# Reordering of the work around the second half's combined value-output projection: cross-bias columns, feature transposes, the combined cross query-key product, and one Pool weight split

A Trainium2 kernel in raw Bass, reviewed for correctness before it was run.

## The reference

~~~python
import numpy as np
import jax
import jax.numpy as jnp
def _softmax(x, axis=-1):
    return jax.nn.softmax(x, axis=axis)
def _gelu(x):
    return jax.nn.gelu(x, approximate=True)
def _silu(x):
    return jax.nn.silu(x)
def _sigmoid(x):
    return jax.nn.sigmoid(x)
def _layernorm(x, axis=-1, eps=1e-05):
    m = jnp.mean(x, axis=axis, keepdims=True)
    v = jnp.var(x, axis=axis, keepdims=True)
    return (x - m) / jnp.sqrt(v + eps)
def _scatter_add(tgt, idx, src, axis=0):
    return tgt.at[idx].add(src)
def _segment_sum(src, seg, n):
    return jax.ops.segment_sum(src, seg, n)
kernel_name = 'mk_xattn_ffn_d1_seqx_r2_d8ec2c'
def setup_inputs(seed: int=0):
    np.random.seed(seed)
    _w = jnp.asarray
    def _rec_inputs():
        import jax
        import jax.numpy as jnp
        _rk = jax.random.key(seed)
        x = 7.22e-05 + 1 * jax.random.normal(jax.random.fold_in(_rk, 1), (8, 100, 512), jnp.float32)
        _lenS = 100 - jax.random.randint(jax.random.fold_in(_rk, 7), (8,), 0, max(1, 100 // 4) + 1, jnp.int32)
        _lenS2 = 722 - jax.random.randint(jax.random.fold_in(_rk, 8), (8,), 0, max(1, 722 // 4) + 1, jnp.int32)
        _ctx_1024P = jax.random.normal(jax.random.fold_in(_rk, 11), (8, 16, 512), jnp.float32)
        _ctx_1024c = jax.random.dirichlet(jax.random.fold_in(_rk, 511), 0.3 * jnp.ones((16,), jnp.float32), (8, 722))
        _ctx_1024t = jnp.einsum('bsk,bkd->bsd', _ctx_1024c, _ctx_1024P)
        _ctx_1024t = _ctx_1024t * jax.lax.rsqrt(jnp.mean(jnp.square(_ctx_1024t)) + 1e-12) * 0.953939
        ctx_1024 = 4.13588e-05 + 0.999923 * (_ctx_1024t + 0.3 * jax.random.normal(jax.random.fold_in(_rk, 611), (8, 722, 512), jnp.float32))
        return (x, ctx_1024)
    x, ctx_1024 = _rec_inputs()
    def _L0_xattn_setup():
        import jax, jax.numpy as jnp
        import numpy as np
        D = 512
        DKQ = 512
        DV = 512
        FF = 2048
        B, T, M = (4, 1024, 1024)
        EPS = 1e-05
        def _ln(x, g, b):
            mu = jnp.mean(x, axis=-1, keepdims=True)
            var = jnp.var(x, axis=-1, keepdims=True)
            return (x - mu) * jax.lax.rsqrt(var + EPS) * g + b
        key = jax.random.key(seed)
        ks = jax.random.split(key, 20)
        s = lambda fan: 1.0 / np.sqrt(fan)
        return {'tgt': jax.random.normal(ks[0], (B, T, D), jnp.float32), 'memory': jax.random.normal(ks[1], (B, M, D), jnp.float32), 'in_proj_w': jax.random.normal(ks[2], (3 * D, D), jnp.float32) * s(D), 'in_proj_b': jnp.zeros((3 * D,), jnp.float32), 'out_proj_w': jax.random.normal(ks[3], (D, D), jnp.float32) * s(D), 'out_proj_b': jnp.zeros((D,), jnp.float32), 'wq': jax.random.normal(ks[4], (DKQ, D), jnp.float32) * s(D), 'bq': jnp.zeros((DKQ,), jnp.float32), 'wk': jax.random.normal(ks[5], (DKQ, D), jnp.float32) * s(D), 'bk': jnp.zeros((DKQ,), jnp.float32), 'wv': jax.random.normal(ks[6], (DV, D), jnp.float32) * s(D), 'bv': jnp.zeros((DV,), jnp.float32), 'w1': jax.random.normal(ks[7], (FF, D), jnp.float32) * s(D), 'b1': jnp.zeros((FF,), jnp.float32), 'w2': jax.random.normal(ks[8], (D, FF), jnp.float32) * s(FF), 'b2': jnp.zeros((D,), jnp.float32), 'g1': jnp.ones((D,), jnp.float32), 'be1': jnp.zeros((D,), jnp.float32), 'g2': jnp.ones((D,), jnp.float32), 'be2': jnp.zeros((D,), jnp.float32), 'g3': jnp.ones((D,), jnp.float32), 'be3': jnp.zeros((D,), jnp.float32)}
    _L0_xattn_all = _L0_xattn_setup()
    _L0_xattn_in = {k: v for k, v in _L0_xattn_all.items() if k in ('in_proj_w', 'in_proj_b', 'out_proj_w', 'out_proj_b', 'wq', 'bq', 'wk', 'bk', 'wv', 'bv', 'w1', 'b1', 'w2', 'b2', 'g1', 'be1', 'g2', 'be2', 'g3', 'be3')}
    del _L0_xattn_all
    def _L0_ffn_setup():
        import jax, jax.numpy as jnp
        import numpy as np
        B, T, D = (1, 1024, 512)
        E, DFF = (8, 2048)
        def _gating(logits):
            S, num_e = logits.shape
            gates = jax.nn.softmax(logits.astype(jnp.float32), axis=1)
            idx1 = jnp.argmax(gates, axis=1)
            mask1 = jax.nn.one_hot(idx1, num_e, dtype=jnp.int32)
            logits_ex1 = jnp.where(mask1.astype(bool), -jnp.inf, logits)
            idx2 = jnp.argmax(logits_ex1, axis=1)
            mask2 = jax.nn.one_hot(idx2, num_e, dtype=jnp.int32)
            loc1 = jnp.cumsum(mask1, axis=0) - 1
            loc2 = jnp.cumsum(mask2, axis=0) - 1 + jnp.sum(mask1, axis=0, keepdims=True)
            loc1_s = jnp.sum(loc1 * mask1, axis=1)
            loc2_s = jnp.sum(loc2 * mask2, axis=1)
            g1 = jnp.sum(gates * mask1, axis=1)
            g2 = jnp.sum(gates * mask2, axis=1)
            denom = jnp.maximum(g1 + g2, jnp.finfo(jnp.float32).eps)
            g1, g2 = (g1 / denom, g2 / denom)
            cap = S
            loc1_sc = jax.nn.one_hot(loc1_s, cap, dtype=jnp.float32)
            loc2_sc = jax.nn.one_hot(loc2_s, cap, dtype=jnp.float32)
            combine = (g1[:, None] * mask1)[:, :, None] * loc1_sc[:, None, :] + (g2[:, None] * mask2)[:, :, None] * loc2_sc[:, None, :]
            dispatch_mask = combine != 0
            return (combine.astype(logits.dtype), dispatch_mask)
        key = jax.random.key(seed)
        k1, k2, k3, k4 = jax.random.split(key, 4)
        x = jax.random.normal(k1, (B, T, D), dtype=jnp.float32)
        Wg = jax.random.normal(k2, (D, E), dtype=jnp.float32) * (1.0 / np.sqrt(D))
        w1 = jax.random.normal(k3, (D, DFF), dtype=jnp.float32) * (1.0 / np.sqrt(D))
        w2 = jax.random.normal(k4, (DFF, D), dtype=jnp.float32) * (1.0 / np.sqrt(DFF))
        return {'x': x, 'Wg': Wg, 'w1': w1, 'w2': w2}
    _L0_ffn_all = _L0_ffn_setup()
    _L0_ffn_in = {k: v for k, v in _L0_ffn_all.items() if k in ('Wg', 'w1', 'w2')}
    del _L0_ffn_all
    return {'x': x, 'ctx_1024': ctx_1024, 'L0_xattn_in_proj_w': _L0_xattn_in['in_proj_w'], 'L0_xattn_in_proj_b': _L0_xattn_in['in_proj_b'], 'L0_xattn_out_proj_w': _L0_xattn_in['out_proj_w'], 'L0_xattn_out_proj_b': _L0_xattn_in['out_proj_b'], 'L0_xattn_wq': _L0_xattn_in['wq'], 'L0_xattn_bq': _L0_xattn_in['bq'], 'L0_xattn_wk': _L0_xattn_in['wk'], 'L0_xattn_bk': _L0_xattn_in['bk'], 'L0_xattn_wv': _L0_xattn_in['wv'], 'L0_xattn_bv': _L0_xattn_in['bv'], 'L0_xattn_w1': _L0_xattn_in['w1'], 'L0_xattn_b1': _L0_xattn_in['b1'], 'L0_xattn_w2': _L0_xattn_in['w2'], 'L0_xattn_b2': _L0_xattn_in['b2'], 'L0_xattn_g1': _L0_xattn_in['g1'], 'L0_xattn_be1': _L0_xattn_in['be1'], 'L0_xattn_g2': _L0_xattn_in['g2'], 'L0_xattn_be2': _L0_xattn_in['be2'], 'L0_xattn_g3': _L0_xattn_in['g3'], 'L0_xattn_be3': _L0_xattn_in['be3'], 'L0_ffn_Wg': _L0_ffn_in['Wg'], 'L0_ffn_w1': _L0_ffn_in['w1'], 'L0_ffn_w2': _L0_ffn_in['w2']}
def reference(x, ctx_1024, L0_xattn_in_proj_w, L0_xattn_in_proj_b, L0_xattn_out_proj_w, L0_xattn_out_proj_b, L0_xattn_wq, L0_xattn_bq, L0_xattn_wk, L0_xattn_bk, L0_xattn_wv, L0_xattn_bv, L0_xattn_w1, L0_xattn_b1, L0_xattn_w2, L0_xattn_b2, L0_xattn_g1, L0_xattn_be1, L0_xattn_g2, L0_xattn_be2, L0_xattn_g3, L0_xattn_be3, L0_ffn_Wg, L0_ffn_w1, L0_ffn_w2):
    import jax
    import jax.numpy as jnp
    def _L0_xattn_ref(tgt, memory, in_proj_w, in_proj_b, out_proj_w, out_proj_b, wq, bq, wk, bk, wv, bv, w1, b1, w2, b2, g1, be1, g2, be2, g3, be3):
        import jax, jax.numpy as jnp
        import numpy as np
        D = 512
        DKQ = 512
        DV = 512
        FF = 2048
        B, T, M = (4, 1024, 1024)
        EPS = 1e-05
        def _ln(x, g, b):
            mu = jnp.mean(x, axis=-1, keepdims=True)
            var = jnp.var(x, axis=-1, keepdims=True)
            return (x - mu) * jax.lax.rsqrt(var + EPS) * g + b
        q = tgt @ in_proj_w[:D].T + in_proj_b[:D]
        k = tgt @ in_proj_w[D:2 * D].T + in_proj_b[D:2 * D]
        v = tgt @ in_proj_w[2 * D:].T + in_proj_b[2 * D:]
        scores = jnp.einsum('btd,bsd->bts', q, k) / jnp.sqrt(jnp.float32(D))
        attn = jax.nn.softmax(scores, axis=-1)
        sa = jnp.einsum('bts,bsd->btd', attn, v) @ out_proj_w.T + out_proj_b
        x = _ln(tgt + sa, g1, be1)
        q1 = x @ wq.T + bq
        k2 = memory @ wk.T + bk
        v2 = memory @ wv.T + bv
        cscores = jnp.einsum('btd,bmd->btm', q1, k2) / jnp.sqrt(jnp.float32(DKQ))
        ca = jnp.einsum('btm,bmd->btd', jax.nn.softmax(cscores, axis=-1), v2)
        x = _ln(x + ca, g2, be2)
        ff = jax.nn.relu(x @ w1.T + b1) @ w2.T + b2
        return _ln(x + ff, g3, be3)
    def _L0_ffn_ref(x, Wg, w1, w2):
        import jax, jax.numpy as jnp
        import numpy as np
        B, T, D = (1, 1024, 512)
        E, DFF = (8, 2048)
        def _gating(logits):
            S, num_e = logits.shape
            gates = jax.nn.softmax(logits.astype(jnp.float32), axis=1)
            idx1 = jnp.argmax(gates, axis=1)
            mask1 = jax.nn.one_hot(idx1, num_e, dtype=jnp.int32)
            logits_ex1 = jnp.where(mask1.astype(bool), -jnp.inf, logits)
            idx2 = jnp.argmax(logits_ex1, axis=1)
            mask2 = jax.nn.one_hot(idx2, num_e, dtype=jnp.int32)
            loc1 = jnp.cumsum(mask1, axis=0) - 1
            loc2 = jnp.cumsum(mask2, axis=0) - 1 + jnp.sum(mask1, axis=0, keepdims=True)
            loc1_s = jnp.sum(loc1 * mask1, axis=1)
            loc2_s = jnp.sum(loc2 * mask2, axis=1)
            g1 = jnp.sum(gates * mask1, axis=1)
            g2 = jnp.sum(gates * mask2, axis=1)
            denom = jnp.maximum(g1 + g2, jnp.finfo(jnp.float32).eps)
            g1, g2 = (g1 / denom, g2 / denom)
            cap = S
            loc1_sc = jax.nn.one_hot(loc1_s, cap, dtype=jnp.float32)
            loc2_sc = jax.nn.one_hot(loc2_s, cap, dtype=jnp.float32)
            combine = (g1[:, None] * mask1)[:, :, None] * loc1_sc[:, None, :] + (g2[:, None] * mask2)[:, :, None] * loc2_sc[:, None, :]
            dispatch_mask = combine != 0
            return (combine.astype(logits.dtype), dispatch_mask)
        d_model = x.shape[2]
        xs = x.reshape(-1, d_model)
        logits = xs @ Wg
        combine, dispatch_mask = _gating(logits)
        dispatched = jnp.einsum('sec,sm->ecm', dispatch_mask.astype(jnp.float32), xs)
        expert_out = jax.nn.relu(dispatched @ w1) @ w2
        out = jnp.einsum('sec,ecm->sm', combine, expert_out)
        return out.reshape(x.shape)
    x = x + _L0_xattn_ref(_layernorm(x, axis=-1), ctx_1024, L0_xattn_in_proj_w, L0_xattn_in_proj_b, L0_xattn_out_proj_w, L0_xattn_out_proj_b, L0_xattn_wq, L0_xattn_bq, L0_xattn_wk, L0_xattn_bk, L0_xattn_wv, L0_xattn_bv, L0_xattn_w1, L0_xattn_b1, L0_xattn_w2, L0_xattn_b2, L0_xattn_g1, L0_xattn_be1, L0_xattn_g2, L0_xattn_be2, L0_xattn_g3, L0_xattn_be3)
    x = x + _L0_ffn_ref(_layernorm(x, axis=-1), L0_ffn_Wg, L0_ffn_w1, L0_ffn_w2)
    return x
_drawn_inputs = setup_inputs
def setup_inputs(seed=0):
    import zlib
    import numpy as np
    out = dict(_drawn_inputs(seed))
    spreads = {'L0_xattn_in_proj_b': (0.0, 0.1),
     'L0_xattn_out_proj_b': (0.0, 0.1),
     'L0_xattn_bq': (0.0, 0.8),
     'L0_xattn_bk': (0.0, 0.8),
     'L0_xattn_bv': (0.0, 0.1),
     'L0_xattn_b1': (0.0, 0.269),
     'L0_xattn_b2': (0.0, 0.1),
     'L0_xattn_g1': (1.0, 0.2),
     'L0_xattn_be1': (0.0, 0.1),
     'L0_xattn_g2': (1.0, 0.2),
     'L0_xattn_be2': (0.0, 0.1),
     'L0_xattn_g3': (1.0, 0.2),
     'L0_xattn_be3': (0.0, 0.1)}
    factors = {'L0_ffn_Wg': 8.0}
    for name, (base, spread) in spreads.items():
        noise = np.random.default_rng([zlib.crc32(name.encode()), seed]).standard_normal(out[name].shape)
        drawn = base * np.exp(spread * noise) if base else spread * noise
        out[name] = jnp.asarray(drawn.astype(out[name].dtype))
    for name, factor in factors.items():
        out[name] = (out[name] * factor).astype(out[name].dtype)
    return out
~~~

## The kernel before

This version passed the check below.

Parts that the change does not touch are left out, as marked.

~~~python
from contextlib import ExitStack
import concourse.bass as bass
from concourse import mybir
F32 = mybir.dt.float32
F32R = mybir.dt.float32r
ALU = mybir.AluOpType
ACT = mybir.ActivationFunctionType
AX = mybir.AxisListType
P = 128
B, T, D = 8, 100, 512
M = 722
FF = 2048
NE = 8
N = B * T
HALF = N // 2
HB = B // 2
KC = D // P
MC = (M + P - 1) // P
MH = M // 2
MW = MH + 1
ML = M - (MC - 1) * P
MLA = ML // 16 * 16
NF = FF // D
TA = T // 16 * 16
EPS = 1e-5
F32_EPS = 1.1920928955078125e-07
SCALE = 1.0 / float(D) ** 0.5
WARM_UP = 11
U_Q, U_K, U_VO, S_CQ, S_CK, U_A, U_CV = range(7)
U_F = 7
U_M = U_F + 2 * NF
NU = U_M + 2 * NF
LOADED = [n for n in range(NU) if n not in (U_VO, U_A)]
KINDS = (["fp32", "fp32", "residual", None, None, "split", "residual"]
         + ["relu_bias", "down_residual"] + ["relu_bias", "down_add"] * (NF - 1)
         + ["relu", "down_first"] + ["relu", "down_add"] * (NF - 1))
ORDER = ([(U_Q, 0), (U_K, 0), (U_Q, 1), (U_K, 1), (U_VO, 0), (U_VO, 1)]
# ... lines 38 to 50 left out
POS = {nh: i for i, nh in enumerate(ORDER)}
LAST = {n: max(POS[n, 0], POS[n, 1]) for n in range(NU) if (n, 0) in POS}
SLOT = [{U_Q: 0, U_K: 1, U_VO: 3, S_CQ: 0, S_CK: 1, U_A: 0, U_CV: 1, U_F: 0, U_F + 1: 1}.get(
        n, [2, 0, 1][(n - U_F - 2) % 3]) for n in range(NU)]
BEFORE = {n: max((m for m in LAST if m < n and SLOT[m] == SLOT[n]), default=None) for n in range(NU)}
SPLIT_AT = {LAST[BEFORE[n]] + 1: n for n in LOADED[2:] if BEFORE[n] is not None and n not in (U_CV, U_F)}
SPLIT_AT.update({0: U_K, POS[U_A, 0]: U_CV})
assert len(SPLIT_AT) == len(LOADED) - 3
STRASSEN = (U_F + 2, U_F + 4, U_M + 2, U_M + 4, U_M + 6)
PARTED = U_M + 2
PRODUCTS = 14
MOVED = {U_F + 3: POS[U_F + 2, 0], U_F + 5: POS[U_F + 3, 1], U_M + 5: POS[U_M + 3, 1], U_M + 7: POS[U_M + 5, 1]}
assert all(POS[_n, 1] == POS[_n, 0] + 1 for _n in STRASSEN if _n != PARTED)
SPLIT_AT = {at: n for at, n in SPLIT_AT.items() if n not in STRASSEN and n not in MOVED}
assert not any(at in SPLIT_AT for at in MOVED.values())
SPLIT_AT.update({at: n for n, at in MOVED.items()})
BLOCKS_AT = {(U_F, 1): (U_F + 2, [[], [], [], [0, 1, 2, 3, 4]]), (U_F + 1, 1): (U_F + 2, [[5, 6], [], [], []]),
# ... lines 68 to 71 left out
SUMS_AT = {(U_F + 1, 1): (0, [[], [0], [1], [2, 3]]),
           (U_M + 1, 1): (1, [[0], [1], [2], [3]])}
HANDED = [(0, 0), (0, 1), (0, 2), (0, 3), (1, 2), (1, 3), (1, 0), (1, 1)]
WHOLE = [n for n in LOADED if n not in STRASSEN]
assert all(POS[n, 0] > at for at, n in SPLIT_AT.items() if n in LAST)
for _n in (U_K, U_CV, U_F + 1):
    SPLIT_AT = {at: n for at, n in SPLIT_AT.items() if n != _n}
POOL_UNITS = (U_Q, S_CQ, S_CK, U_CV, U_F, U_F + 1, U_F + 2, U_M, U_M + 1)
C_BQ, C_BK, C_BV, C_BO, C_CBQ, C_CBK, C_CBV, C_B1 = 0, 4, 8, 12, 16, 20, 24, 28
C_B2, C_G1, C_E1, C_G2, C_E2, C_WG = 44, 48, 52, 56, 60, 64
C_ALL = C_WG + KC * NE
def act_writes(n):
    return KINDS[n] in ("fp32", "split", "relu_bias", "relu", "down_first")
def dve_writes(n):
    return KINDS[n] not in ("fp32", "down_first")
def groups(n, h):
    if n not in STRASSEN:
        return KC
# ... lines 90 to 95 left out
def gemm_count(n, h, e):
    return sum(groups(m, p) for m, p in ORDER[:POS[n, h]]) + e + 1
def gemm_through(n):
    m, h = ORDER[LAST[n]]
    return gemm_count(m, h, groups(m, h) - 1)
def part_of(n, i):
    first = handed(n, 0)
# ... lines 103 to 113 left out
def build(nc, x, ctxt, ctxn, wvo, wts, consts, g3, be3, out):
    with ExitStack() as ctx:
        def sem(name):
            return ctx.enter_context(nc.semaphore(name))
# ... lines 118 to 126 left out
        HS = KC * HALF * 4
        def halves(name, region, dt=F32R, start=0, step=2 * HS):
            return [sb(name + str(h), region, start + step * h, [P, KC, HALF], dt) for h in range(2)]
        XH = halves("XH", "X")
        XL = halves("XL", "X", start=HS)
        XS = halves("XS", "X", F32)
# ... lines 133 to 135 left out
        AH = halves("AH", "R1")
        AL = halves("AL", "R1", start=HS)
        AT = halves("AT", "R1", F32, HS)
        XK = [sb("XK%d" % h, "R1", 2 * HS + HS * h, [P, KC, HALF]) for h in range(2)]
        QH = halves("QH", "R2")
        QL = halves("QL", "R2", start=HS)
        acc = halves("acc", "R2", F32, step=HS)
        tok = sb("tok", "R3", 0, [T, B, D])
        CTS = KC * 724 * 4
# ... lines 145 to 164 left out
        WH = [sb("WH%d" % i, r, o, [P, KC, D], F32R) for i, (r, o) in enumerate(wat)]
        WL = [sb("WL%d" % i, r, o + 8192, [P, KC, D], F32R) for i, (r, o) in enumerate(wat)]
        WR = sb("WR", "W", 32768, [P, KC, D])
        WRK = sb("WRK", "R6", KC * M * 4, [P, KC, D])
        XF = [sb("XF0", "R6", 16384, [P, KC, HALF]), sb("XF1", "R2", 2 * HS, [P, KC, HALF])]
        TH = sb("TH", "R4", 0, [P, 8, HALF], F32R)
        TL = [sb("TL0", "R4", 2 * HS, [P, 6, HALF], F32R), sb("TL1", "R2", 3 * HS, [P, 2, HALF], F32R)]
        TS = [sb("TS0", "R4", 2 * HS, [P, 6, HALF]), sb("TS1", "R2", 3 * HS, [P, 2, HALF])]
        WXH = [sb("WXH0", "R5", 8192, [P, 3, 2, D // 2], F32R), sb("WXH1", "R2", 2 * HS, [P, 3, 2, D // 2], F32R)]
        WXL = [sb("WXL0", "R5", 14336, [P, 3, 2, D // 2], F32R), sb("WXL1", "R6", 16384, [P, 3, 2, D // 2], F32R)]
        WXS = [sb("WXS0", "R5", 14336, [P, 3, 2, D // 2]), sb("WXS1", "R6", 16384, [P, 3, 2, D // 2])]
        WS = [sb("WS%d" % i, r, o + 8192, [P, KC, D]) for i, (r, o) in enumerate(wat[:3])]
        mid = sb("mid", "R5", 20480, [P, 2, HALF])
        VH, VL = [sb(name, "R4", o, [P, KC, D], F32R) for name, o in (("VH", 0), ("VL", 8192))]
        OH, OL = [sb(name, "R1", o, [P, KC, D], F32R) for name, o in (("OH", 0), ("OL", 8192))]
        VR, OR = [sb(name, "R2", o, [P, KC, D]) for name, o in (("VR", 0), ("OR", 8192))]
# ... lines 181 to 214 left out
        ps = ctx.enter_context(nc.psum_tensor("ps", [P, 8, 512], F32))
# ... lines 216 to 263 left out
        s_att, s_att_high, s_att_low = sem("s_att"), sem("s_att_high"), sem("s_att_low")
        qk_made = sem("qk_made")
        qk_high, qk_low = sem("qk_high"), sem("qk_low")
        u_o_ready, u_q_ready, u_k_ready = sem("u_o_ready"), sem("u_q_ready"), sem("u_k_ready")
# ... lines 268 to 348 left out
        def product(n, i, e):
            first = groups(n, 0)
            i = 2 * i + e
            return gemm_count(n, 0, i) if i < first else gemm_count(n, 1, i - first)
# ... lines 353 to 498 left out
        def _(pool):
# ... lines 500 to 507 left out
            def inverse_deviation(i, h):
                pool.wait_ge(stats_ready, i + 1)
                pool.tensor_tensor(rstd[:, HB * h:HB * (h + 1)], veps[:, :], nhalf[:, :],
                                   ALU.pow).then_inc(rstd_ready, 1)
            def split_weights(n, chunks=range(KC)):
                for k in chunks:
                    pool.wait_ge(w_high, KC * WHOLE.index(n) + k + 1)
                    pool.tensor_tensor(WL[SLOT[n]][:, k, :], WR[:, k, :], raw(WH[SLOT[n]][:, k, :]),
                                       ALU.subtract).then_inc(w_low_pool, 1)
            def split_cn(b, i):
                pool.wait_ge(cn_high, 3 * b + i + 1)
                pool.tensor_tensor(cnL[:, 2 * i:2 * i + 2, :], raw_cn(b, i),
# ... lines 520 to 559 left out
                pool.wait_ge(feature_sum, 4 * f + 2)
                pool.tensor_tensor(t4, t2, b21, ALU.subtract).then_inc(feature_sum, 1)
                pool.tensor_tensor(t3, b22, b12, ALU.subtract).then_inc(feature_sum, 1)
            split_o(1)
            inverse_deviation(0, 0)
            pool.wait_ge(nmr_ready, 1)
            split_o(3)
            split_weights(U_Q, range(KC // 2))
            for k in range(KC // 2, KC):
                pool.wait_ge(w_high, KC * WHOLE.index(U_K) + k + 1)
                pool.tensor_tensor(WL[SLOT[U_K]][:, k, :], WRK[:, k, :], raw(WH[SLOT[U_K]][:, k, :]),
                                   ALU.subtract).then_inc(wk_low_pool, 1)
            inverse_deviation(1, 1)
            pool.wait_ge(vo_made, KC)
            for t in (ctH[0], ctL[0]):
                pool.memset(t[:, :, M:724].bitcast(F32), 0.0).then_inc(pads_set, 1)
            split_weights(S_CQ)
            split_weights(S_CK)
            inverse_deviation(2, 0)
            inverse_deviation(3, 1)
            pool.wait_ge(to_feat, 16)
            for t in (ctH[1], ctL[1]):
                pool.memset(t[:, :, M:724].bitcast(F32), 0.0).then_inc(pads_set, 1)
            for t in prob:
                pool.memset(t[:, M:MC * P], 0.0).then_inc(pads_set, 1)
            split_weights(U_CV)
            for b in range(1, B):
                split_cn(b, 2)
            split_weights(U_F)
            inverse_deviation(4, 0)
            split_weights(U_F + 1)
            inverse_deviation(5, 1)
            pool.wait_ge(dve_evac, dve_count(U_F, 0, KC - 1))
            sum_blocks(U_F + 2)
            sum_features(0)
            sum_blocks(U_F + 4)
            pool.wait_ge(xres_loaded, 32)
            pool.wait_ge(gb_loaded, 32)
            pool.wait_ge(dve_evac, dve_count(U_F + 6, 0, KC - 1))
            for b in range(B):
                pool.tensor_tensor(tok[:, b, :], tok[:, b, :], be3b[0:T, :], ALU.add).then_inc(xres_ready, 1)
            inverse_deviation(6, 0)
            split_weights(U_M)
            inverse_deviation(7, 0)
            split_weights(U_M + 1)
            inverse_deviation(8, 1)
            split_block(PARTED, 0)
            split_block(PARTED, 1)
            inverse_deviation(9, 1)
            pool.wait_ge(to_feat, 8 * 3 + KC + 1)
            split_block(PARTED, 2)
            sum_blocks(PARTED)
            sum_features(1)
            sum_blocks(U_M + 4)
            sum_blocks(U_M + 6)
        @block.tensor
        def _(pe):
            def unit(n, h, groups=range(KC), chunks=range(KC)):
                at = POS[n, h]
                mh, ml = operand[n]
                for e in groups:
                    pn, ph = ORDER[at - 1]
                    if n == U_VO:
                        pe.wait_ge(s_att_low, KC * h + e + 1)
                    elif (n, h) == (U_CV, 0) and e >= 2:
                        pe.wait_ge(dve_evac, dve_count(n, h, e - 2))
                    elif (n, h) == (U_CV, 1):
                        if e < 2:
                            pe.wait_ge(dve_evac, dve_count(U_CV, 0, e + 2))
                        elif e == 2:
                            pe.wait_ge(c_att_sb, B)
                        else:
                            pe.wait_ge(c_attT_low, B)
                    elif (pn, ph) == (PARTED, 0):
                        at_parted = STRASSEN.index(PARTED)
                        if e < 2:
                            pe.wait_ge(first_copied, 2 * at_parted + e + 1)
                        else:
                            pe.wait_ge(before_relu, 8 * at_parted + e - 1)
                    elif pn == PARTED:
                        pe.wait_ge(before_relu, 8 * STRASSEN.index(PARTED) + e + 3)
                    elif pn in STRASSEN:
                        if e < 2:
                            pe.wait_ge(before_relu, 8 * STRASSEN.index(pn) + e + 3)
                        else:
                            pe.wait_ge(two_summed, 2 * STRASSEN.index(pn) + e - 1)
                    elif at >= 1:
# ... lines 647 to 718 left out
            def last_group():
# ... lines 720 to 722 left out
                for c in range(2):
# ... lines 724 to 732 left out
                    mm.then_inc(gemm_done, 1)
            def to_features(i, h, tiles):
                pe.wait_ge(tok_ready, 8 * i + HB * (h + 1))
                if i == 0 and h == 1:
                    pe.wait_ge(vo_low, KC)
                first = 0 if i == 0 and h == 0 else 4
                for k in range(KC):
                    for j in range(HB):
                        mm = pe.transpose(ps[:, first + k, j * T:(j + 1) * T], tiles[:, j, k * P:(k + 1) * P],
                                          ident[0:T, 0:T])
                    mm.then_inc(to_feat, 1)
# ... lines 744 to 757 left out
                        elif h == 1:
                            pe.wait_ge(x_ready, 8 * i + j + 1)
                            if i == 3:
                                pe.wait_ge(x_copied, j + 1)
                        else:
                            pe.wait_ge(x_ready, 8 * min(i, 4))
                        mm = pe.transpose(ps[0:T, 4 + j, k * P:(k + 1) * P], src[h][:, k, j * T:(j + 1) * T],
                                          ident[:, :])
                        if k == KC - 1 or (i, h, k) == (4, 1, KC - 2):
                            mm.then_inc(to_tok, 1)
            def self_scores(h):
                pe.wait_ge(act_evac, act_count(U_K, h, KC - 1))
                pe.wait_ge(x_ready, 2 * KC)
                for j in range(HB):
                    cols = slice(j * T, (j + 1) * T)
                    for k in range(KC):
                        mm = pe.matmul(ps[0:T, 4 + h, cols], qT[h][:, k, cols], kT[h][:, k, cols],
                                       start=(k == 0), stop=(k == KC - 1))
                mm.then_inc(s_scores, 1)
            def combine_high(k):
                pe.wait_ge(o_high, k + 1)
                for e in range(KC):
                    pe.matmul(ps[:, 4 + e, :], VH[:, k, e * P:(e + 1) * P], OH[:, k, :], start=(k == 0), stop=False)
            def combine_low(k):
                pe.wait_ge(v_low, k + 1)
                for e in range(KC):
                    pe.matmul(ps[:, 4 + e, :], VL[:, k, e * P:(e + 1) * P], OH[:, k, :], start=False, stop=False)
                if k % 2 == 0:
                    pe.wait_ge(o_low, k // 2 + 1)
                else:
                    pe.wait_ge(o_low_pool, k // 2 + 1)
                for e in range(KC):
                    mm = pe.matmul(ps[:, 4 + e, :], VH[:, k, e * P:(e + 1) * P], OL[:, k, :], start=False,
                                   stop=(k == KC - 1))
                    if k == KC - 1:
                        mm.then_inc(vo_made, 1)
            def combine_bias():
                pe.wait_ge(x_ready, 2 * KC)
                pe.wait_ge(u_o_ready, 1)
                for e in range(KC):
                    mm = pe.matmul(ps[:, 7, e:e + 1], u_o[:, e * P:(e + 1) * P], ones1[:, :], start=True, stop=True)
                mm.then_inc(vo_bias, 1)
            def combine_cross(k):
                wait_w_low(pe, S_CQ, k)
                wait_w_low(pe, S_CK, k)
                qh, ql = WH[SLOT[S_CQ]], WL[SLOT[S_CQ]]
                kh, kl = WH[SLOT[S_CK]], WL[SLOT[S_CK]]
                if k == 0:
                    pe.wait_ge(gv_ready, 2)
                for e in range(KC):
                    if k == 0:
                        pe.wait_ge(dve_evac, dve_count(U_VO, 1, e))
                    dst, cols = ps[:, e, :], slice(e * P, (e + 1) * P)
                    pe.matmul(dst, qh[:, k, cols], kh[:, k, :], start=(k == 0), stop=False)
                    pe.matmul(dst, qh[:, k, cols], kl[:, k, :], start=False, stop=False)
                    mm = pe.matmul(dst, ql[:, k, cols], kh[:, k, :], start=False, stop=(k == KC - 1))
                    if k == KC - 1:
                        mm.then_inc(qk_made, 1)
            def combine_cross_bias(g, u, ready):
                pe.wait_ge(ready, 1)
                pe.wait_ge(dve_evac, dve_count(U_VO, 0, g))
                pe.wait_ge(s_att_low, KC + g + 1)
                for e in range(KC):
                    mm = pe.matmul(ps[:, g, HALF + e:HALF + e + 1], u[:, e * P:(e + 1) * P], ones1[:, :],
                                   start=True, stop=True)
                mm.then_inc(gv_made, 1)
            def self_prob_transpose(h):
                pe.wait_ge(s_norm, h + 1)
                if h == 1:
                    pe.wait_ge(vob_ready, 1)
                for j in range(HB):
                    mm = pe.transpose(ps[0:T, 6 + h, j * T:(j + 1) * T], sprob[h][:, j, :], ident[0:T, 0:T])
                mm.then_inc(s_probT, 1)
            def self_attend(h):
                pe.wait_ge(s_probT_sb, h + 1)
                for k in range(KC):
                    if h == 0:
                        pe.wait_ge(act_evac, act_count(U_K, 1, k))
                    else:
                        pe.wait_ge(dve_evac, dve_count(U_VO, 0, k))
                    for j in range(HB):
                        mm = pe.matmul(ps[:, k, j * T:(j + 1) * T], tok[:, HB * h + j, k * P:(k + 1) * P],
                                       sprobT[h][:, j, :], start=True, stop=True)
                    mm.then_inc(s_att, 1)
            def key_bias_columns():
                pe.wait_ge(x_ready, 16)
                for b in range(B):
                    if b % HB == 0:
                        pe.wait_ge(key_ready, b // HB + 1)
                    mm = pe.matmul(ps[0:T, 6, b:b + 1], keyX[b // HB][:, b % HB * T:(b % HB + 1) * T], ones1[:, :],
                                   start=True, stop=True)
                mm.then_inc(c_col, 1)
# ... lines 850 to 911 left out
                pe.wait_ge(g_rows_sb, 2)
                for b in range(B):
                    mm = pe.transpose(ps[0:T, 6, 2 * NE * b:2 * NE * (b + 1)], glog[:, b * T:(b + 1) * T],
                                      ident[0:2 * NE, 0:2 * NE])
                mm.then_inc(g_cols, 1)
            def units(stretch):
                for n, h in stretch:
                    if n in STRASSEN:
                        if h == 0:
                            strassen(n)
                    elif KINDS[n - 1] == "relu_bias" and n - 1 not in STRASSEN:
                        first_two(n, h)
                        unit(n, h, [2, 3])
                    else:
                        unit(n, h)
            tiles = [tok[:, 0:HB, :], tok[:, HB:B, :]]
            tiles2 = [tok2[:, 0:HB, :], tok2[:, HB:B, :]]
            pe.wait_ge(pool_init, 1)
            for _ in range(WARM_UP):
                pe.matmul(ps[:, 3, 0:P], ident[:, :], ident[:, :], start=True, stop=True)
            for k in range(KC - 1):
                combine_high(k)
                combine_low(k)
            combine_high(KC - 1)
            to_features(0, 0, tiles[0])
            combine_low(KC - 1)
            unit(U_Q, 0)
            unit(U_K, 0, [0])
            to_features(0, 1, tiles[1])
            unit(U_K, 0, [1, 2, 3])
            unit(U_Q, 1)
            self_scores(0)
            unit(U_K, 1)
            self_prob_transpose(0)
            combine_bias()
            self_scores(1)
            self_attend(0)
            unit(U_VO, 0, [0, 1, 2])
            self_prob_transpose(1)
            unit(U_VO, 0, [3])
            self_attend(1)
            to_tokens(1, 0, U_VO, XS)
            unit(U_VO, 1, [0])
            combine_cross_bias(1, u_q, u_q_ready)
            unit(U_VO, 1, [1])
            combine_cross_bias(2, u_k, u_k_ready)
            unit(U_VO, 1, [2])
            to_features(1, 0, tiles[0])
            unit(U_VO, 1, [3])
            combine_cross(0)
            to_tokens(1, 1, U_VO, XS)
            combine_cross(1)
            combine_cross(2)
            combine_cross(3)
            to_features(1, 1, tiles[1])
            unit(U_A, 0)
            unit(U_A, 1, [0])
            cross_scores(0)
            unit(U_A, 1, [1])
            key_bias_columns()
            unit(U_A, 1, [2, 3])
            cross_prob_transpose(0)
            cross_scores(1)
            for b in range(B):
                cross_attend(b)
                if b + 1 < B:
                    cross_prob_transpose(b + 1)
                if b + 2 < B:
                    cross_scores(b + 2)
                else:
                    unit(U_CV, 0, [[0, 1], [2, 3]][b + 2 - B])
                cross_attend_transpose(b)
            to_tokens(2, 0, U_CV, XS)
            unit(U_CV, 1, [0, 1, 2])
            to_features(2, 0, xn[0])
            unit(U_CV, 1, [3])
            unit(U_F, 0, [0])
            to_tokens(2, 1, U_CV, XS)
            unit(U_F, 0, [1, 2, 3])
            first_two(U_F + 1, 0)
            to_features(2, 1, xn[1])
            unit(U_F + 1, 0, [2, 3])
            units(ORDER[POS[U_F, 1]:POS[U_M - 3, 1]])
            unit(U_M - 3, 1, [0])
            to_tokens(3, 0, U_M - 1, acc)
            unit(U_M - 3, 1, [1, 2, 3])
            unit(U_M - 2, 1)
            first_two(U_M - 1, 1)
            to_features(3, 0, tiles2[0])
            unit(U_M - 1, 1, [2, 3])
            unit(U_M, 0, [0])
            to_tokens(3, 1, U_M - 1, acc)
            unit(U_M, 0, [1, 2, 3])
            unit(U_M + 1, 0)
            strassen(PARTED, [0])
            to_features(3, 1, tiles2[1])
            strassen(PARTED, [1])
            unit(U_M, 1)
# ... lines 1010 to 1023 left out
        def _(act):
            def split_weights(n, k):
                raw_weights = WRK if n == U_K else WR
                if n == U_Q and k == 0:
# ... lines 1028 to 1044 left out
            def split_ct(b, i):
# ... lines 1046 to 1050 left out
                act.activation(ctH[b % 2][:, 2 * i:2 * i + 2, 0:M], raw_ct(b, i), ACT.Copy).then_inc(ct_high, 1)
            def split_cn(b, i):
                wait_cn_loaded(act, b, i)
                if b >= 1:
                    act.wait_ge(c_chunk, MC * (b - 1) + 2 * i + 2)
                act.activation(cnH[:, 2 * i:2 * i + 2, :], raw_cn(b, i), ACT.Copy).then_inc(cn_high, 1)
            def unit(n, h, groups=range(KC)):
                for e in groups:
                    src = ps[:, bank(n, h, e), 0:HALF]
                    kind = KINDS[n]
# ... lines 1061 to 1077 left out
                    if POS[n, h] in SPLIT_AT:
                        for k in [[0, 1], [2], [3], []][e]:
                            split_weights(SPLIT_AT[POS[n, h]], k)
                    if (n, h) in SUMS_AT:
                        f, here = SUMS_AT[n, h]
# ... lines 1083 to 1114 left out
            def strassen(n):
                copy_first(n)
                for p in range(2):
                    if POS[n, p] in SPLIT_AT:
                        for k in range(KC):
                            split_weights(SPLIT_AT[POS[n, p]], k)
                relu(n, range(len(HANDED)))
            def units(stretch):
# ... lines 1123 to 1196 left out
            def cross_attendedT(b):
                act.wait_ge(c_attT, b + 1)
                act.activation(tokens(AH, b), ps[:, 3, 0:KC * T].rearrange("p (k t) -> p k t", k=KC),
                               ACT.Copy).then_inc(c_attT_high, 1)
            tiles = [tok[:, 0:HB, :], tok[:, HB:B, :]]
            tiles2 = [tok2[:, 0:HB, :], tok2[:, HB:B, :]]
            def split_vo(k):
# ... lines 1204 to 1207 left out
            for k in range(KC):
                split_vo(k)
            normalise(0, 0, tiles[0])
            split_weights(U_Q, 0)
            split_weights(U_Q, 1)
            norm_features(0, 0)
            split_weights(U_Q, 2)
            split_weights(U_Q, 3)
            for e in range(KC):
                act.wait_ge(vo_made, e + 1)
                act.activation(WH[SLOT[U_VO]][:, e, :], ps[:, 4 + e, :], ACT.Copy).then_inc(vo_high, 1)
            act.wait_ge(consts_loaded, 16)
            act.activation(wgS[:, :, 0:NE], cst[:, C_WG:C_ALL].rearrange("p (k e) -> p k e", k=KC),
                           ACT.Copy).then_inc(small_high, 1)
            for k in range(KC):
                split_weights(U_K, k)
            unit(U_Q, 0, [0, 1, 2])
            normalise(0, 1, tiles[1])
            unit(U_Q, 0, [3])
            unit(U_K, 0, [0])
            norm_features(0, 1)
            unit(U_K, 0, [1, 2, 3])
            split_ct(0, 0)
            unit(U_Q, 1)
            self_exp(0)
            split_ct(0, 1)
            unit(U_K, 1, [0])
            self_normalise(0)
            unit(U_K, 1, [1, 2, 3])
            self_probT(0)
            self_exp(1)
            self_attended(0)
            self_normalise(1)
            unit(U_VO, 0, [0, 1, 2])
            self_probT(1)
            unit(U_VO, 0, [3])
            self_attended(1)
            normalise(1, 0, tiles[0])
            norm_features(1, 0)
            split_cn(0, 0)
            split_cn(0, 1)
            normalise(1, 1, tiles[1])
            split_cn(0, 2)
            act.wait_ge(qk_made, KC)
            for e in range(KC):
                act.activation(WH[SLOT[U_A]][:, e, :], ps[:, e, :], ACT.Copy).then_inc(qk_high, 1)
            norm_features(1, 1)
            act.wait_ge(gv_ready, 2)
            unit(U_A, 0)
            act.wait_ge(key_ready, 1)
            unit(U_A, 1, [0])
            split_ct(1, 0)
            for k in range(KC):
                split_weights(U_CV, k)
            unit(U_A, 1, [1])
            split_ct(1, 1)
            cross_exp(0)
            unit(U_A, 1, [2, 3])
            cross_probT(0)
            split_ct(2, 0)
            cross_exp(1)
            split_ct(2, 1)
            for b in range(B):
                if b + 1 < B:
                    split_cn(b + 1, 0)
                    split_cn(b + 1, 1)
                cross_attended(b)
                if b + 1 < B:
                    cross_probT(b + 1)
                    split_cn(b + 1, 2)
                if b + 3 < B:
                    split_ct(b + 3, 0)
                if b + 2 >= B:
                    unit(U_CV, 0, [[0, 1], [2, 3]][b + 2 - B])
                if b + 2 < B:
                    cross_exp(b + 2)
                if b + 3 < B:
                    split_ct(b + 3, 1)
                cross_attendedT(b)
                if b == B - 2:
                    for k in range(KC):
                        split_weights(U_F, k)
            normalise(2, 0, xn[0])
            norm_features(2, 0)
            split_weights(U_F + 1, 0)
            split_weights(U_F + 1, 1)
            unit(U_F, 0, [0])
            split_weights(U_F + 1, 2)
            split_weights(U_F + 1, 3)
            unit(U_F, 0, [1, 2, 3])
            normalise(2, 1, xn[1])
# ... lines 1299 to 1338 left out
        def _(dve):
            steps = [0]
            def settle(ins):
                steps[0] += 1
                ins.then_inc(dve_step, 1)
                dve.wait_ge(dve_step, steps[0])
            def split_weights(n, k):
                dve.wait_ge(w_high, KC * WHOLE.index(n) + k + 1)
                raw_weights = WRK if n == U_K else WR
                dve.tensor_tensor(WL[SLOT[n]][:, k, :], raw_weights[:, k, :], raw(WH[SLOT[n]][:, k, :]),
                                  ALU.subtract).then_inc(w_low, 1)
            def split_ct(b, i):
                dve.wait_ge(ct_high, 2 * b + i + 1)
                dve.tensor_tensor(ctL[b % 2][:, 2 * i:2 * i + 2, 0:M], raw_ct(b, i),
                                  raw(ctH[b % 2][:, 2 * i:2 * i + 2, 0:M]), ALU.subtract).then_inc(ct_low, 1)
            def split_cn(b, i):
                dve.wait_ge(cn_high, 3 * b + i + 1)
                dve.tensor_tensor(cnL[:, 2 * i:2 * i + 2, :], raw_cn(b, i),
                                  raw(cnH[:, 2 * i:2 * i + 2, :]), ALU.subtract).then_inc(cn_low, 1)
            def unit(n, h, groups=range(KC)):
                for e in groups:
                    src = ps[:, bank(n, h, e), 0:HALF]
                    kind = KINDS[n]
# ... lines 1362 to 1393 left out
                    if POS[n, h] in SPLIT_AT and SPLIT_AT[POS[n, h]] not in POOL_UNITS:
                        for k in [[0, 1], [2], [3], []][e]:
                            split_weights(SPLIT_AT[POS[n, h]], k)
                    if (n, h) in SUMS_AT:
                        f, here = SUMS_AT[n, h]
# ... lines 1399 to 1413 left out
            def strassen(n, parts=range(2)):
# ... lines 1415 to 1432 left out
                if 0 in parts:
# ... lines 1434 to 1436 left out
                    for p in range(2):
                        if POS[n, p] in SPLIT_AT and SPLIT_AT[POS[n, p]] not in POOL_UNITS:
                            for k in range(KC):
                                split_weights(SPLIT_AT[POS[n, p]], k)
                if n == PARTED and 0 in parts:
                    low(0)
# ... lines 1443 to 1524 left out
            def norm_features(i, h, chunks=range(KC)):
                for k in chunks:
# ... lines 1527 to 1529 left out
                    dve.tensor_tensor(half(XL, h, k), src, raw(half(XH, h, k)), ALU.subtract).then_inc(x_ready, 1)
            def key_vector(i, g):
                dve.wait_ge(gv_made, i if i else 2)
                dve.wait_ge(gemm_done, gemm_count(U_VO, 1, g))
# ... lines 1534 to 1632 left out
            def finish(h, chunks, before):
                dve.wait_ge(g_weight, 1)
                cols = slice(chunks[0] * P, (chunks[-1] + 1) * P)
                for j in range(HB):
                    b = HB * h + j
                    dve.wait_ge(to_tok, before + j + 1)
                    dve.scalar_tensor_tensor(out=outb[:, b, cols], in0=ps[0:T, 4 + j, cols],
                                             scalar=gsm[:, 6, b:b + 1], in1=tok[:, b, cols], op0=ALU.mult,
                                             op1=ALU.add).then_inc(out_ready, 1)
            tiles = [tok[:, 0:HB, :], tok[:, HB:B, :]]
            tiles2 = [tok2[:, 0:HB, :], tok2[:, HB:B, :]]
            def split_v(k):
# ... lines 1645 to 1654 left out
            split_o(2)
            normalise(0, 0, tiles[0])
            split_v(3)
            norm_features(0, 0)
            for k in range(KC // 2, KC):
                dve.wait_ge(w_high, k + 1)
                dve.tensor_tensor(WL[SLOT[U_Q]][:, k, :], WR[:, k, :], raw(WH[SLOT[U_Q]][:, k, :]),
                                  ALU.subtract).then_inc(w0_low, 1)
            for e in range(KC):
                dve.wait_ge(vo_high, e + 1)
                dve.tensor_tensor(WL[SLOT[U_VO]][:, e, :], ps[:, 4 + e, :], raw(WH[SLOT[U_VO]][:, e, :]),
                                  ALU.subtract).then_inc(vo_low, 1)
            statistics(1, None)
            split_weights(U_K, 0)
            split_weights(U_K, 1)
            normalise(0, 1, tiles[1])
            norm_features(0, 1)
            dve.wait_ge(small_high, 1)
            dve.tensor_tensor(wgS[:, :, NE:2 * NE], cst[:, C_WG:C_ALL].rearrange("p (k e) -> p k e", k=KC),
                              raw(wgS[:, :, 0:NE]), ALU.subtract).then_inc(small_low, 1)
            unit(U_K, 0)
            split_ct(0, 0)
            unit(U_Q, 1)
            bias_product(u_o, OR, C_BV, None, u_o_ready)
            settle(dve.tensor_tensor(qk[:, :], cst[:, C_CBQ:C_CBQ + KC], cst[:, C_CBK:C_CBK + KC], ALU.mult))
            dve.tensor_reduce(qks[:, 0:1], qk[:, :], AX.X, ALU.add).then_inc(qks_ready, 1)
            self_max(0)
            self_normalise(0)
            split_ct(0, 1)
            bias_product(u_q, WR, C_CBK, S_CQ, u_q_ready)
            dve.wait_ge(vo_bias, 1)
            dve.tensor_tensor(vob[:, :], ps[:, 7, 0:KC], cst[:, C_BO:C_BO + KC], ALU.add).then_inc(vob_ready, 1)
            self_max(1)
            self_attended(0)
            self_normalise(1)
            dve.wait_ge(vob_ready, 1)
            unit(U_VO, 0, [0, 1])
            bias_product(u_k, WR, C_CBQ, S_CK, u_k_ready, [0])
            unit(U_VO, 0, [2])
            bias_product(u_k, WR, C_CBQ, S_CK, u_k_ready, [1])
            unit(U_VO, 0, [3])
            bias_product(u_k, WR, C_CBQ, S_CK, u_k_ready, [2, 3])
            self_attended(1)
            statistics(0, 0)
            unit(U_VO, 1, [0])
            normalise(1, 0, tiles[0])
            unit(U_VO, 1, [1])
            key_vector(1, 1)
            unit(U_VO, 1, [2])
            key_vector(0, 2)
            affine_features(1, 0, [1])
            norm_features(1, 0, [0, 1])
            affine_features(1, 0, [3])
            norm_features(1, 0, [2])
            unit(U_VO, 1, [3])
            norm_features(1, 0, [3])
            statistics(1, HB)
            split_cn(0, 0)
            key_product(0, 0)
            normalise(1, 1, tiles[1])
            split_cn(0, 1)
            split_cn(0, 2)
            for e in range(KC):
                dve.wait_ge(qk_high, e + 1)
                dve.tensor_tensor(WL[SLOT[U_A]][:, e, :], ps[:, e, :], raw(WH[SLOT[U_A]][:, e, :]),
                                  ALU.subtract).then_inc(qk_low, 1)
            affine_features(1, 1)
            norm_features(1, 1)
            key_product(0, 1)
            unit(U_A, 0, [0])
            key_product(0, 2)
            unit(U_A, 0, [1])
            key_product(0, 3)
            unit(U_A, 0, [2])
            key_product(1, 0)
            unit(U_A, 0, [3])
            key_product(1, 1)
            unit(U_A, 1, [0])
            key_product(1, 2)
            key_product(1, 3)
            split_ct(1, 0)
            unit(U_A, 1, [1])
            dve.wait_ge(c_col, 1)
            dve.tensor_copy(cshift[:, :], ps[0:T, 6, 0:B]).then_inc(c_col_sb, 1)
            dve.wait_ge(c_col_sb, 1)
            settle(dve.tensor_scalar(cscaled[:, :], cshift[:, :], SCALE, None, ALU.mult))
            cross_max(0)
            split_ct(1, 1)
            unit(U_A, 1, [2, 3])
            cross_recip(0)
            cross_probT(0)
            split_ct(2, 0)
            cross_max(1)
            split_ct(2, 1)
            for b in range(B):
                if b + 1 < B:
                    split_cn(b + 1, 0)
                    split_cn(b + 1, 1)
                    cross_recip(b + 1)
                    cross_probT(b + 1)
                if b + 2 < B:
                    cross_max(b + 2)
                if b + 3 < B:
                    split_ct(b + 3, 0)
                if b + 2 >= B:
                    unit(U_CV, 0, [[0, 1], [2, 3]][b + 2 - B])
                if b + 3 < B:
                    split_ct(b + 3, 1)
                cross_attendedT(b)
# ... lines 1764 to 1812 left out
def kernel(**inputs):
# ... lines 1814 to 1844 left out
    args = [nc.dram_tensor(n, v.shape, mb.dt.from_np(v.dtype), kind="ExternalInput").ap() for n, v in arrays.items()]
    args.append(nc.dram_tensor("out", (B, T, D), F32, kind="ExternalOutput").ap())
# ... lines 1847 to 1850 left out
~~~

## The change

The change shortens the stretch between self-attention and cross-attention. The tensor engine transposes the first normalised half to features earlier, then forms the two cross-bias vectors. The second half's feature transposes go in the middle of the last combined query-key step, so ScalarE and VectorE can start splitting finished banks of that product as each one completes. On Pool, the last chunk of one weight split moves behind a layernorm reciprocal deviation, so that the deviation is not held up by a late weight chunk.

~~~diff
--- before.py
+++ after.py
@@ -598,10 +598,11 @@
             pool.wait_ge(dve_evac, dve_count(U_F + 6, 0, KC - 1))
             for b in range(B):
                 pool.tensor_tensor(tok[:, b, :], tok[:, b, :], be3b[0:T, :], ALU.add).then_inc(xres_ready, 1)
             inverse_deviation(6, 0)
-            split_weights(U_M)
+            split_weights(U_M, range(KC - 1))
             inverse_deviation(7, 0)
+            split_weights(U_M, [KC - 1])
             split_weights(U_M + 1)
             inverse_deviation(8, 1)
             split_block(PARTED, 0)
             split_block(PARTED, 1)
@@ -796,16 +797,16 @@
                 pe.wait_ge(u_o_ready, 1)
                 for e in range(KC):
                     mm = pe.matmul(ps[:, 7, e:e + 1], u_o[:, e * P:(e + 1) * P], ones1[:, :], start=True, stop=True)
                 mm.then_inc(vo_bias, 1)
-            def combine_cross(k):
+            def combine_cross(k, groups=range(KC)):
                 wait_w_low(pe, S_CQ, k)
                 wait_w_low(pe, S_CK, k)
                 qh, ql = WH[SLOT[S_CQ]], WL[SLOT[S_CQ]]
                 kh, kl = WH[SLOT[S_CK]], WL[SLOT[S_CK]]
                 if k == 0:
                     pe.wait_ge(gv_ready, 2)
-                for e in range(KC):
+                for e in groups:
                     if k == 0:
                         pe.wait_ge(dve_evac, dve_count(U_VO, 1, e))
                     dst, cols = ps[:, e, :], slice(e * P, (e + 1) * P)
                     pe.matmul(dst, qh[:, k, cols], kh[:, k, :], start=(k == 0), stop=False)
@@ -950,21 +951,20 @@
             self_prob_transpose(1)
             unit(U_VO, 0, [3])
             self_attend(1)
             to_tokens(1, 0, U_VO, XS)
-            unit(U_VO, 1, [0])
+            unit(U_VO, 1, [0, 1, 2])
+            to_features(1, 0, tiles[0])
             combine_cross_bias(1, u_q, u_q_ready)
-            unit(U_VO, 1, [1])
             combine_cross_bias(2, u_k, u_k_ready)
-            unit(U_VO, 1, [2])
-            to_features(1, 0, tiles[0])
             unit(U_VO, 1, [3])
             combine_cross(0)
             to_tokens(1, 1, U_VO, XS)
             combine_cross(1)
             combine_cross(2)
-            combine_cross(3)
+            combine_cross(3, [0, 1])
             to_features(1, 1, tiles[1])
+            combine_cross(3, [2, 3])
             unit(U_A, 0)
             unit(U_A, 1, [0])
             cross_scores(0)
             unit(U_A, 1, [1])
@@ -1246,11 +1246,12 @@
             norm_features(1, 0)
             split_cn(0, 0)
             split_cn(0, 1)
             normalise(1, 1, tiles[1])
-            split_cn(0, 2)
-            act.wait_ge(qk_made, KC)
             for e in range(KC):
+                if e == 2:
+                    split_cn(0, 2)
+                act.wait_ge(qk_made, e + 1)
                 act.activation(WH[SLOT[U_A]][:, e, :], ps[:, e, :], ACT.Copy).then_inc(qk_high, 1)
             norm_features(1, 1)
             act.wait_ge(gv_ready, 2)
             unit(U_A, 0)
@@ -1697,28 +1698,28 @@
             self_attended(1)
             statistics(0, 0)
             unit(U_VO, 1, [0])
             normalise(1, 0, tiles[0])
-            unit(U_VO, 1, [1])
-            key_vector(1, 1)
-            unit(U_VO, 1, [2])
-            key_vector(0, 2)
+            unit(U_VO, 1, [1, 2])
             affine_features(1, 0, [1])
             norm_features(1, 0, [0, 1])
             affine_features(1, 0, [3])
             norm_features(1, 0, [2])
+            key_vector(1, 1)
+            key_vector(0, 2)
             unit(U_VO, 1, [3])
             norm_features(1, 0, [3])
             statistics(1, HB)
             split_cn(0, 0)
             key_product(0, 0)
             normalise(1, 1, tiles[1])
-            split_cn(0, 1)
-            split_cn(0, 2)
             for e in range(KC):
+                if e == 2:
+                    split_cn(0, 1)
                 dve.wait_ge(qk_high, e + 1)
                 dve.tensor_tensor(WL[SLOT[U_A]][:, e, :], ps[:, e, :], raw(WH[SLOT[U_A]][:, e, :]),
                                   ALU.subtract).then_inc(qk_low, 1)
+            split_cn(0, 2)
             affine_features(1, 1)
             norm_features(1, 1)
             key_product(0, 1)
             unit(U_A, 0, [0])
~~~

## The check

The check is the build for the chip, then a run in the instruction-level simulator with its race detector on. The run must end, and the outputs must be finite and agree with the reference within bounds. The ways it can end:

A. it passes
B. a data race: two accesses to the same memory (SBUF, PSUM or DRAM) that nothing orders, a PSUM bank conflict among them
C. a semaphore race: a wait that different increments can meet, or an increment or clear that is not ordered with a wait and can change what the wait sees
D. deadlock or hang: instructions wait on each other for ever, whether the build finds the cycle, the simulator stops, or the run times out
E. NaN or inf turns up in an output or on the way
F. wrong values: finite, but they differ from the reference by more than the check allows
G. a read of memory that was never written or still holds another tile's data, or an access out of bounds
H. the build refuses the kernel: no space, an operand or instruction that the hardware rules do not allow, or a check of the builder such as low-precision accumulation
I. the chip stops the program with an error

## The review, before the run

**Bias columns in banks 1 and 2 (least trusted).** `combine_cross_bias(g, ...)` writes `ps[:, g, HALF + e:HALF + e + 1]`, columns 400 to 403 of bank g, for g = 1 and 2. `unit(U_VO, 1)` group g leaves its result in columns 0 to 399 of the same bank. VectorE reads it as `src = ps[:, bank(n, h, e), 0:HALF]`.

Before the change, the bias for bank 1 came ahead of `unit(U_VO, 1, [1])`, and the one for bank 2 ahead of `[2]`. VectorE's evacuation waited for the later gemm, so it was ordered behind the bias write. Now `unit(U_VO, 1, [0, 1, 2])` comes first and the bias matmuls land after the gemm, exactly when VectorE may be evacuating.

The waits in `combine_cross_bias` were not touched:
- `ready` is an old event.
- `dve_count(U_VO, 0, g)` names the first half, not the second.
- `s_att_low >= KC + g + 1` covers only the attention values that were in the bank earlier.

The only new thing in between on the tensor engine is `to_features(1, 0)`, with `tok_ready >= 8 + 4 = 12`. VectorE runs `unit(U_VO, 1, [0])`, `normalise(1, 0, ...)`, then `unit(U_VO, 1, [1, 2])`. The normalise supplies its share of `tok_ready` before the evacuation of banks 1 and 2 begins. ScalarE's share does not follow that evacuation either. So no visible semaphore orders the VectorE read of bank 1 or 2 before the TensorE write.

The bytes differ (0–399 against 400–403), but bank and quadrants are the same. The Trainium skill's PSUM page says such pairs collide even at disjoint columns and must be guarded by bank and quadrant. The existing waits in `combine_cross_bias` protect only disjoint columns, so the code already follows that rule. The missing wait is `dve_count(U_VO, 1, g)`.

In time, sixteen transposes probably outlast one or two evacuations. A detector that looked only at actual overlap might stay silent, but one that looks for ordering would not.

**Key vectors.** `key_vector(1, 1)` and `(0, 2)` wait for `gv_made` 1 and 2. `combine_cross(0)` waits for `gv_ready` 2 and each `dve_count(U_VO, 1, e)` before overwriting the banks. Safe.

**Slot 0 reuse.** `S_CQ` and `U_A` share slot 0. ScalarE now writes `WH[0][:, 0, :]` and `[:, 1, :]` while `combine_cross(3, [2, 3])` is still to run, but that call reads only chunk 3. Chunk 2 is written after `qk_made` 3, chunk 3 after `qk_made` 4. VectorE's `WL` writes follow `qk_high`. Safe.

**Product banks.** `qk_made` rises in order e = 0..3 at k = 3. ScalarE and VectorE read banks 0 and 1 while the tensor engine uses 4–7, then 2 and 3. Open accumulation in banks 2 and 3 is not touched by `to_features(1, 1)`. Safe.

**Banks 4–7.** `to_tokens(1, 1)` waits for `x_ready >= 9 + j`, which the four `norm_features(1, 0)` chunks supply. Safe.

**Progress.** `to_features(1, 1)` needs `tok_ready` 16; both engines normalise before their product loops, so no cycle. `split_cn(0, 1)` and `(0, 2)` on VectorE wait for `cn_high` 2 and 3, and ScalarE raises 3 before it waits for `qk_made` 3. Counts are unchanged.

**Pool split of `U_M`.** The order of `w_low_pool` increments stays the same. `inverse_deviation(7, 0)` waits for `stats_ready` 8. A deadlock through ScalarE would need it to block on chunk 0 of `U_M + 1` before the first layer-3 normalise. By the slot rule that split belongs to `(U_M - 1, 1)`, and `U_M`'s own to `(U_M - 2, 1)`, so this is unlikely, though the ScalarE lines are not shown.

**Numerics.** The arithmetic is the same. The bias matmul's `start=True` clears written-bits, not the finished projection data.

Chances: A 0.22, B 0.66, C 0.02, D 0.06, E 0.01, F 0.01, G 0.01, H 0.01, I 0.00.

Forecast: B

## The result

The version failed with a data race.

~~~text
PsumBankConflict: PSUM bank conflict (core 0): PE WRITE(ps) and the earlier DVE READ(ps) both use PSUM bank 1, partitions 0-31, and nothing orders them: the earlier instruction is DVE instruction #101 and engine PE is only synchronized with DVE instructions through #100. Two engines may not access one 2048-byte PSUM bank within the same 32-partition quadrant at the same time, reads included and whether or not their bytes overlap (here partitions 0-127 on DVE and 0-127 on PE): the bank is one single-ported RAM per partition and the hardware does not arbitrate. On trn2 the NEFF runs to completion and NRT reports TRAINIUM_NC_ERROR_TYPE_PSUM_COLLISION (NRT_EXEC_COMPLETED_WITH_ERR, code 1004), a colliding read can return corrupted data and a colliding Activation or DVE write is mostly dropped; measured for every pairing of a PE write, an Activation read or write and a DVE read or write in one block, clean across quadrants and across banks. Order the two with a semaphore wait, or put them on different banks. (neuron-cc's scheduler fences such pairs, in a pass concourse does not run; Tile serializes the accesses to each PSUM bank.)
Prior Instruction I-5202 : DVE TensorScalarPtr wait:S[gemm_done]>=22 out=[dt.float32@XS1_54_set+400:[[1600, 128], [1, 400]]] in=[dt.float32@ps_set+512:[[4096, 128], [1, 400]], dt.float32@vob_147_set+1:[[4, 128], [1, 1]], dt.float32@XH1_50_set+400:[[1600, 128], [1, 400]]] op0=AluOpType.add reverse0=False op1=AluOpType.add reverse1=False apply_transpose=False is_tensor_scalar_addr=False is_scalar_tensor_tensor=True is_tensor_tensor_scan=False negate_second_output=False  update:S[dve_step]++1
Current Instruction I-1122 :  PE Matmult wait:S[s_att_low]>=6 out=[dt.float32@ps_set+912:[[4096, 128], [1, 1]]] in=[dt.float32@ones1_145_set:[[1, 128], [1, 1]], dt.float32@u_q_140_set:[[512, 128], [1, 128]]] start_tensor_calc=True stop_tensor_calc=True tile_size=(128, 128) tile_position=(0, 0) 
~~~

## The repair

A later version passed the same check. Against the failing version:

~~~diff
--- before.py
+++ after.py
@@ -810,20 +810,19 @@
                         pe.wait_ge(dve_evac, dve_count(U_VO, 1, e))
                     dst, cols = ps[:, e, :], slice(e * P, (e + 1) * P)
                     pe.matmul(dst, qh[:, k, cols], kh[:, k, :], start=(k == 0), stop=False)
                     pe.matmul(dst, qh[:, k, cols], kl[:, k, :], start=False, stop=False)
                     mm = pe.matmul(dst, ql[:, k, cols], kh[:, k, :], start=False, stop=(k == KC - 1))
                     if k == KC - 1:
                         mm.then_inc(qk_made, 1)
             def combine_cross_bias(g, u, ready):
                 pe.wait_ge(ready, 1)
-                pe.wait_ge(dve_evac, dve_count(U_VO, 0, g))
-                pe.wait_ge(s_att_low, KC + g + 1)
+                pe.wait_ge(dve_evac, dve_count(U_VO, 1, g))
                 for e in range(KC):
                     mm = pe.matmul(ps[:, g, HALF + e:HALF + e + 1], u[:, e * P:(e + 1) * P], ones1[:, :],
                                    start=True, stop=True)
                 mm.then_inc(gv_made, 1)
             def self_prob_transpose(h):
                 pe.wait_ge(s_norm, h + 1)
                 if h == 1:
                     pe.wait_ge(vob_ready, 1)
                 for j in range(HB):
~~~

## Why

**What the two instructions are.** The PE instruction writes `ps_set+912`, which is 512 + 400, so bank 1, column 400. It reads `u_q` and `ones1` and carries `wait:S[s_att_low]>=6`. That is the first matmul of `combine_cross_bias(1, u_q, u_q_ready)`: `HALF` is 800 // 2 = 400, and `KC + g + 1` is 4 + 1 + 1 = 6.

The DVE instruction reads 400 columns from `ps_set+512` with `vob` column 1 and writes `XS1` at +400. It waits for `gemm_done >= 22`. Five units of four groups precede `(U_VO, 1)` in `ORDER`, so `gemm_count(U_VO, 1, 1)` is 20 + 1 + 1 = 22. This is the evacuation of group 1 in `unit(U_VO, 1, [1, 2])`.

**Why it was ordered before.** The passing version ran, on the tensor engine:

- `unit(U_VO, 1, [0])`
- `combine_cross_bias(1, u_q, u_q_ready)`
- `unit(U_VO, 1, [1])`

The bias matmuls stood ahead of the gemm that raises `gemm_done` to 22. VectorE's read waited for that gemm, so it came after the bias write. The helper's waits only had to cover the bank's previous users. These were the first half's evacuation (`dve_count(U_VO, 0, g)`) and the attention result (`s_att_low`).

**Why it is not ordered now.** The change runs `unit(U_VO, 1, [0, 1, 2])`, then `to_features(1, 0, tiles[0])`, and only then the bias matmuls. The gemm for bank 1 now comes first, and VectorE may read the bank from that point on. The helper's waits still name the earlier users.

The new step in between, `to_features(1, 0, ...)`, waits for `tok_ready >= 12`. On VectorE, `normalise(1, 0, tiles[0])` stands directly before `unit(U_VO, 1, [1, 2])`. So that wait can vouch for nothing later than the normalise. The message fits: PE is synchronised through DVE #100, and the evacuation is #101. The columns differ (0–399 against 400–403), but the bank and all four quadrants are shared.

**The repair.** One line cures it: `pe.wait_ge(dve_evac, dve_count(U_VO, 1, g))`. The bias write to bank g now waits for VectorE to finish evacuating that bank's second-half group. This is a real order between the two instructions, and the run passed. Because it is written in `g`, it also covers the second call, bank 2 with `u_k`, which had the same shape. The message shown reports one conflict, on bank 1, so bank 2 does not appear in it.

The two removed waits are tidying. `unit` already makes the tensor engine wait for `s_att_low` at `KC * h + e + 1`. For half 1 and group g this is the same value, and it now comes earlier in the same program. The first-half `dve_evac` wait is covered by the larger second-half count.

The new wait closes no cycle. The gemms that VectorE's `unit(U_VO, 1, [1, 2])` waits for precede the bias call on the tensor engine, `key_vector` comes later on VectorE, and the repaired run ended.

The repair leaves every other line of the change in place. The Pool split, the divided `combine_cross(3, ...)` and the bank-by-bank splits on ScalarE and VectorE therefore had no part in the failure. Moving the bias calls back before their gemms should also restore the order (not run).

**Not settled.** The body of `normalise` is left out, so which instruction is #100 is an inference from code order. Nor does the message say whether the read and the write overlapped in simulated time; it speaks only of missing order.

## On a chip

If the two accesses overlap in time, the run's result is at risk: the Trainium skill's PSUM page says a TensorE write and a VectorE read in one bank and quadrant raise `PSUM_COLLISION` (status 1004) even at disjoint columns, and the read mostly returns wrong data. Here that could corrupt the residual values written to `XS`. Whether the two do overlap in this kernel's timing is not shown.

## The review in hindsight

The review named the fault and the right letter. The deciding step was comparing the helper's position with the gemm it shares a bank with: "Now `unit(U_VO, 1, [0, 1, 2])` comes first and the bias matmuls land after the gemm". It then read each wait for which user of the bank it covers: "`dve_count(U_VO, 0, g)` names the first half, not the second."

It also tested the one new synchronisation in between, `tok_ready >= 12`, and saw that the normalise behind it precedes the evacuation on VectorE. The message's #100 and #101 agree with that. The wait it called missing, `dve_count(U_VO, 1, g)`, is the one the repair added.

One small weakness: "sixteen transposes probably outlast one or two evacuations" is a guess about time with no cycle count behind it. It fed the doubt that a checker of actual overlap might stay silent; the review rightly added that one looking for ordering would not, and the message is about missing order.

## What to carry to other kernels

When a helper is moved past another user of the same PSUM bank, list that bank's users again in the new order and check that the waits put each user after every earlier user on another engine. A wait that was sufficient at the old position may still be met at the new one while covering only an older user. Disjoint columns give no protection: on trn2, guard by bank and quadrant, reads included. A semaphore wait that happens to stand in between vouches for nothing that the other engine does after the increment it waited for.
